# A change to a kernel

A Trainium2 kernel in raw Bass. Each change is traced through the code before it is run; then its result is given, and at the end why.

## The inputs

From the reference program:

~~~python
kernel_name = 'mk_flamingo_gated_d2_seqx_r8_6de8d7'
~~~

The reference program's inputs, by name, type and shape:

~~~text
x: float32 [16, 128, 256]
ctx_2048: float32 [16, 128, 256]
mask_Bx1x2048_fk1: float32 [16, 1, 256]
g_xattn: float32 [2]
g_ffn: float32 [2]
L0_xattn_time_decay: float32 [256]
L0_xattn_time_first: float32 [256]
L0_ffn_gate_w: float32 [704, 256]
L0_ffn_up_w: float32 [704, 256]
L0_ffn_down_w: float32 [256, 704]
L0_ffn_gate_s: float32 [704]
L0_ffn_up_s: float32 [704]
L0_ffn_down_s: float32 [256]
L1_xattn_Wq: float32 [128, 128]
L1_xattn_bq: float32 [128]
L1_xattn_Wk: float32 [128, 128]
L1_xattn_bk: float32 [128]
L1_xattn_Wv: float32 [128, 128]
L1_xattn_bv: float32 [128]
L1_ffn_Wg: float32 [256, 8]
L1_ffn_W1: float32 [8, 256, 352]
L1_ffn_W3: float32 [8, 256, 352]
L1_ffn_W2: float32 [8, 352, 256]
L1_ffn_sw1: float32 [256, 352]
L1_ffn_sw3: float32 [256, 352]
L1_ffn_sw2: float32 [352, 256]
~~~

## The kernel

This version passes the check below. Parts that the changes do not touch are left out, as marked.

~~~python
from contextlib import ExitStack
import concourse.bass as bass
from concourse import mybir
fp32 = mybir.dt.float32
bf16 = mybir.dt.bfloat16
u32 = mybir.dt.uint32
ALU = mybir.AluOpType
ACT = mybir.ActivationFunctionType
AX = mybir.AxisListType
P = 128
B, C = 16, 256
NG, GB = 4, 4
GT = GB * P
# ... lines 14 to 17 left out
NE, EH = 8, 352
NH = -(-EH // P)
CAP = B * P // NE
SLOTS = NE * CAP
ROW = C + 2
# ... lines 23 to 25 left out
def width(i, n):
    return min(P, n - i * P)
class Chain:
    def __init__(self, eng, sem, start=0):
        self.eng, self.sem, self.start, self.n = eng, sem, start, 0
    def do(self, ins):
        ins.then_inc(self.sem, 1)
        self.n += 1
        return self.n
    def wait(self, n=None):
        self.eng.wait_ge(self.sem, self.start + (self.n if n is None else n))
def flamingo_kernel(nc, x, ctx, mask, g_xattn, g_ffn, time_decay, time_first, gate_wT, up_wT, down_wT,
# ... lines 38 to 46 left out
    with ExitStack() as keep:
        def sb(name, shape, dt=fp32, where=keep):
            return where.enter_context(nc.sbuf_tensor(name, shape, dt))
        def sem(name, where=keep):
            return where.enter_context(nc.semaphore(name))
        psum = keep.enter_context(nc.psum_tensor("psum", [P, 8 * 512], fp32))
        bank = [psum[:, i * 512:(i + 1) * 512] for i in range(8)]
        X = sb("X", [P, B, C])
# ... lines 55 to 61 left out
        wsh1 = sb("wsh1", [P, 2, EH])
        wsh3 = sb("wsh3", [P, 2, EH])
        wsh2 = sb("wsh2", [P, NH, C])
# ... lines 65 to 71 left out
        zeros = sb("zeros", [P, 2 * (C + 1)])
        space_w = sb("space_w", [P, 4 * INTER + NI * C])
        space_a = sb("space_a", [P, 4, 2 * GT])
        gw = space_w[:, 0:2 * INTER].rearrange("p (h i) -> p h i", h=2)
        uw = space_w[:, 2 * INTER:4 * INTER].rearrange("p (h i) -> p h i", h=2)
        dw = space_w[:, 4 * INTER:].rearrange("p (i c) -> p i c", c=C)
        Z4 = space_w[:, 0:B * ROW].rearrange("p (b c) -> p b c", c=ROW)
        Z2 = space_a[:, 0, :].rearrange("p (b c) -> p b c", b=GB)
        ZT, TH, H1 = (space_a[:, i, :].rearrange("p (h t) -> p h t", h=2) for i in (1, 2, 3))
        ZT4 = space_a[:, :, :].rearrange("p a t -> p (a t)").rearrange("p (h t) -> p h t", h=2)
        stats4 = sb("stats4", [P, B, 6])
        mv4 = sb("mv4", [P, B, 2])
        veps4 = sb("veps4", [P, B])
        rstd4 = sb("rstd4", [P, B])
        m_ln = sem("m_ln")
        m_var = sem("m_var")
        m_rstd = sem("m_rstd")
# ... lines 89 to 94 stand in the diff
            eng.sem_inc(s_alone[{nc.sync: "sp", nc.vector: "dve", nc.tensor: "pe", nc.gpsimd: "pool"}[eng]], 1)
        def layer_norm_stats(ch, src, n, stats=stats, mv=mv, veps=veps):
            for i in range(n):
                last = ch.do(ch.eng.bn_stats(stats[:, i, :], src(i)))
            ch.wait(last)
            alone(ch.eng)
            for i in range(n):
                last = ch.do(ch.eng.bn_aggr(mv[:, i, :], stats[:, i, :]))
            ch.wait()
            return ch.eng.tensor_scalar(veps[:, 0:n], mv[:, 0:n, 1], EPS, None, ALU.add)
        def layer_norm_steps(ch, src, dst, n, s_var, s_rstd, nth):
            layer_norm_stats(ch, src, n).then_inc(s_var, 1)
            ch.eng.wait_ge(s_rstd, nth)
            for i in range(n):
                last = ch.eng.tensor_scalar(dst(i), src(i), mv[:, i, 0:1], rstd[:, i:i + 1],
                                            ALU.subtract, ALU.mult)
# ... lines 111 to 126 left out
                .then_inc(m_var, 1)
        def dve_normalise(dve, g):
            dve.wait_ge(m_rstd, g + 1)
            for t in range(GB * g, GB * (g + 1)):
                last = dve.tensor_scalar(Z4[:, t, 0:C], X[:, t, :], mv4[:, t, 0:1], rstd4[:, t:t + 1],
                                         ALU.subtract, ALU.mult)
            last.then_inc(m_z4, 1)
        def pool_power4(pool, g):
            pool.wait_ge(m_var, g + 1)
            pool.tensor_tensor(rstd4[:, GB * g:GB * (g + 1)], veps4[:, GB * g:GB * (g + 1)], neghalf[:, :],
                               ALU.pow).then_inc(m_rstd, 1)
        def pe_turn4(pe, g, h, to):
            pe.wait_ge(m_z4, g + 1)
            if g > 0:
                pe.wait_ge(m_zt, 2 * g + h - 1)
# ... lines 142 to 147 stand in the diff
        with ExitStack() as part:
            wkv = part.enter_context(ExitStack())
            def sbp(name, shape, dt=fp32):
                return sb(name, shape, dt, part)
            def sbw(name, shape, dt=fp32):
                return sb(name, shape, dt, wkv)
            def semp(name):
                return sem(name, part)
            at_one = []
            def primed(name):
                at_one.append(semp(name))
                return at_one[-1]
            hgs = sbp("hgs", [P, NI])
            hgu = sbp("hgu", [P, NI])
            HP = sbp("HP", [P, 8, GT])
# ... lines 163 to 165 left out
            G3 = NG - 1
# ... lines 167 to 175 left out
            CTX = sbw("CTX", [P, B, C])
            dsb = sbw("dsb", [P, C])
# ... lines 178 to 187 left out
            DEC = sbw("DEC", [P, 2, GT])
# ... lines 189 to 193 left out
            Z1 = sbw("Z1", [P, GB, C])
# ... lines 195 to 204 left out
            SA = sbw("SA", [P, 2, GT])
            SB = sbw("SB", [P, 2, GT])
            NUM = sbw("NUM", [P, 2, GT])
            DEN = sbw("DEN", [P, 2, GT])
            Y = sbw("Y", [P, 2, GT])
# ... lines 210 to 272 left out
            def later(count):
                return not isinstance(count, int) or count > 0
            def pe_wkv_in(pe, g, h, WB=WB):
                n = 2 * g + h
                before = 2 if n == 2 else 2 * n
# ... lines 278 to 281 left out
                if later(n - 1):
                    pe.wait_ge(s_exp, before)
# ... lines 284 to 288 left out
                if later(n - 1):
                    pe.wait_ge(s_pab, before)
# ... lines 291 to 294 left out
            def pe_keys_values(pe, u):
                j, side = divmod(u, 2)
                if u == 0:
                    pe.wait_ge(s_wkv, 32)
                if side == 0 and j % 2 == 0:
# ... lines 300 to 302 left out
                if side == 0:
# ... lines 304 to 311 left out
            def act_keys_values(act, u):
                j, side = divmod(u, 2)
                act.wait_ge(s_pr, u + 1)
                if side == 0:
# ... lines 316 to 361 left out
            def pe_wkv_out(pe, g, WB=WB):
                pe.wait_ge(s_y, 2 * g + 2)
                for k in range(2):
                    for b in range(2):
                        for h in range(2):
                            i = 2 * k + b
                            last = pe.transpose(WB[k][:, b * C + h * P:b * C + (h + 1) * P],
                                                Y[:, h, i * P:(i + 1) * P], ident[:])
                    last.then_inc(s_yT, 1)
            def dve_x1(dve, g, WB=WB):
                for k in range(2):
                    dve.wait_ge(s_yT, 2 * g + k + 1)
                    xs = X[:, bass.ds(GB * g + 2 * k, 2), :].rearrange("p b c -> p (b c)")
# ... lines 375 to 378 left out
            xt_tile = lambda g: (lambda i: X[:, bass.ds(GB * g + i, 1), :].rearrange("p b c -> p (b c)"))
            def dve_stats1(dve, ch, g):
                if isinstance(g, int) and g < 2:
# ... lines 382 to 424 left out
            HALF_T = GT // 2
            def pe_gu(pe, g, i, sides=(0, 1)):
                for side in sides:
                    if i == 0 and side == 0:
                        pe.wait_ge(s_zt, 2 * g + 2)
                    if i >= 2 and side == 0:
                        pe.wait_ge(s_h, 1 + NI * g + i - 1)
                    to, w = bank[2 * (i % 2) + side], (gw, uw)[side]
# ... lines 433 to 439 left out
                    last.then_inc((s_gate, s_gu)[side], 1)
            def columns(i):
                return slice(0, HALF_T if i == NI - 1 else GT)
# ... lines 443 to 446 left out
            def dve_h1(dve, ch, g, i):
                n = columns(i)
                dve.wait_ge(s_th, NI * g + i + 1)
                ch.do(dve.scalar_tensor_tensor(out=H1[:, i % 2, n], in0=TH[:, i % 2, n], scalar=1.0,
                                               in1=bank[2 * (i % 2)][:, n], op0=ALU.add, op1=ALU.mult))
            def dve_h(dve, ch, g, i):
# ... lines 453 to 457 left out
                dve.scalar_tensor_tensor(out=HP[:, i, n], in0=H1[:, i % 2, n], scalar=hgu[:, i:i + 1],
                                         in1=bank[2 * (i % 2) + 1][:, n], op0=ALU.mult,
                                         op1=ALU.mult).then_inc(s_h, 1)
            def pe_down(pe, g, j, DB, between=None):
# ... lines 462 to 464 left out
                to = [DB[f][:, j * C:(j + 1) * C] for f in range(2)]
# ... lines 466 to 478 left out
            def dve_x2(dve, g, DB, ks=(0, 1)):
                for k in ks:
                    dve.wait_ge(s_dn, 1 + 2 * g + k + 1)
                    xs = X[:, bass.ds(GB * g + 2 * k, 2), :].rearrange("p b c -> p (b c)")
                    dve.scalar_tensor_tensor(out=xs, in0=DB[k][:, :], scalar=tg[:, 2:3], in1=xs,
                                             op0=ALU.mult, op1=ALU.add).then_inc(s_x2, 1)
            def xb(b):
                return X[:, bass.ds(b, 1), :].rearrange("p b c -> p (b c)")
# ... lines 487 to 491 left out
            def dve_z3(dve, b):
                dve.wait_ge(a_rstd, b // GB + 1 if isinstance(b, int) else NG)
                if later(b):
                    dve.wait_ge(a_proj, b)
                dve.tensor_scalar(Z3[:], xb(b), mv3[:, bass.ds(b, 1), 0], rstd3[:, bass.ds(b, 1)], ALU.subtract, ALU.mult).then_inc(a_z3, 1)
# ... lines 497 to 512 left out
            def pool_keys(pool, g, k):
# ... lines 514 to 517 left out
                pool.tensor_tensor(QK[:, T:2 * T], KR[:, bass.ds(b, 1), :].rearrange("p b t -> p (b t)"), MB[:, k, :], ALU.mult)
# ... lines 519 to 529 left out
            def sp_mask(sp, g, k):
                sp.dma_start(MB[:, k, :], mask[bass.ds(GB * g + k, 1), :].broadcast_to([P, T])).then_inc(a_cx[k], 16)
            def sp_store(sp, g, k):
# ... lines 533 to 535 left out
                to = stack_scr[bass.ds(b, 1), :, 0:6 * P, :].rearrange("o q (r c) t -> (o c) q r t", c=P)
                for side, block, parts in ((0, 0, (0, 3)), (1, 0, (3, 6)), (0, 3, (0, 2)), (1, 3, (4, 6)),
                                           (0, 5, (0, 1)), (1, 5, (5, 6))):
                    lo, hi = parts
                    dst, src = to[:, side, block:block + hi - lo, :], PARTS[:, lo:hi, :]
# ... lines 541 to 552 left out
            def dve_one_of_last(dve, ch, i):
                if i < GB:
                    ch.do(dve.bn_stats(stats3[:, i, :], X[:, GB * G3 + i, :]))
# ... lines 556 to 558 left out
                for t in range(GB):
                    ch.do(dve.bn_aggr(mv3[:, GB * G3 + t, :], stats3[:, t, :]))
                ch.wait()
                dve.tensor_scalar(veps3[:, GB * G3:B], mv3[:, GB * G3:B, 1], EPS, None, ALU.add).then_inc(a_var, 1)
# ... lines 563 to 569 left out
            with nc.Block() as block:
                @block.sync
                def _(sp):
                    for primed_sem in at_one:
                        sp.sem_inc(primed_sem, 1)
                    def load_x(g, landed=s_x):
                        sp.dma_start(X[:, bass.ds(GB * g, GB), :], xt[:, bass.ds(GB * g, GB), :]).then_inc(landed, 16)
# ... lines 577 to 608 left out
                    for dst, src in ((wgt[:, :, 0:NE], Wg.rearrange("(h p) e -> p h e", p=P)),
                                     (wsh1[:, :, :], sw1.rearrange("(h p) e -> p h e", p=P)),
                                     (wsh3[:, :, :], sw3.rearrange("(h p) e -> p h e", p=P)),
                                     (wsh2[:, 0:2, :], sw2[0:2 * P, :].rearrange("(i p) c -> p i c", p=P)),
                                     (wsh2[0:EH - 2 * P, 2, :], sw2[2 * P:EH, :])):
# ... lines 614 to 618 left out
                    def mask_rows(side, lo, hi):
                        return stack_scr[:, side, (48 + lo) * HEADS:(48 + hi) * HEADS, :]
# ... lines 621 to 640 left out
                def _(act):
# ... lines 642 to 680 left out
                    with act.Fori(0, NG - 2) as g:
# ... lines 682 to 685 left out
                def _(pool):
# ... lines 687 to 708 left out
                    pool.tensor_tensor(dw[:, :, :], dw[:, :, :], dsb[:, :].unsqueeze(1).broadcast_to([P, NI, C]),
# ... lines 710 to 734 left out
                    with pool.Fori(0, NG - 2) as g:
# ... lines 736 to 738 left out
                def _(pe):
# ... lines 740 to 755 left out
                    def pe_group(g, last):
# ... lines 757 to 773 left out
                        if last:
                            pe_gu(pe, G3, 0)
                            pe.wait_ge(s_x2, 1 + 2 * G3)
# ... lines 777 to 780 left out
                def _(dve):
                    ch = Chain(dve, s_dvech)
# ... lines 783 to 821 left out
                    before = ch.n
                    ln3 = Chain(dve, s_ln3)
# ... lines 824 to 851 left out
                    with dve.Fori(0, NG - 2) as g:
                        dve_group(Chain(dve, s_dvech, before + CH1 * g), g, False)
                    before += CH1 * (NG - 2)
                    dve_group(Chain(dve, s_dvech, before), NG - 2, True)
                    after_wkv.append(before + CH1_LAST)
# ... lines 857 to 859 left out
            with ExitStack() as att:
                def sbp(name, shape, dt=fp32):
                    return sb(name, shape, dt, att)
                def semp(name):
                    return sem(name, att)
# ... lines 865 to 951 left out
                def pe_both(pe, to_score, to_turn, p):
                    i, st = p // 2, p % 2
                    for n, half in ((2 * p, 1), (2 * p + 1, 0)):
                        to = SBK3[THIRDS[n]]
                        if first(GB * to_turn[0] + to_turn[1]) and p == 0:
                            pe.wait_ge(s_x2, 1 + 2 * G3 + n + 1)
# ... lines 958 to 992 left out
                def pool_z3(pool, pch, b):
                    pool.wait_ge(a_rstd, b // GB + 1 if isinstance(b, int) else NG)
                    pool.wait_ge(a_proj, b)
                    pch.do(pool.tensor_tensor(Z3[:], xb(b), mv3[:, bass.ds(b, 1), 0].broadcast_to([P, T]), ALU.subtract))
                    pch.wait()
                    pool.tensor_tensor(Z3[:], Z3[:], rstd3[:, bass.ds(b, 1)].broadcast_to([P, T]), ALU.mult).then_inc(a_z3, 1)
# ... lines 999 to 1010 left out
                def dve_y(dve, ch, b):
                    ch.wait()
                    for tt in range(2):
                        x = slice(HEADS * tt, HEADS * (tt + 1))
                        last = dve.scalar_tensor_tensor(
                            out=YA[:, tt, :].rearrange("p (x d) -> p x d", d=HD), in0=yt[:, x, 0:HD],
                            scalar=maskG[:, tt, bass.ds(b, 1)],
# ... lines 1018 to 1042 left out
                def pool_vp(pool, pch, g, k):
# ... lines 1044 to 1046 left out
                    pch.do(pool.tensor_tensor(VF[:, :, :], VR[:, bass.ds(b, 1), :, :].rearrange("p b s c -> p (b s) c"),
# ... lines 1048 to 1051 left out
                    for i in range(2):
                        last = pool.tensor_tensor(by_parity(VP[:, k, :, :, 2 * HD * i:2 * HD * i + HD], i),
                                                  by_parity(VF[:, :, :].rearrange("p s (h d) -> p s h d", d=HD), i),
                                                  maskT[:, :, bass.ds(b, 1)].unsqueeze(3).broadcast_to([P, 2, HALF, HD]), ALU.mult)
# ... lines 1056 to 1071 left out
                def sp_fill(sp, g, k):
# ... lines 1073 to 1078 left out
                    scr = stack_scr[bass.ds(b, 1), :, :, :].rearrange("o q (r f h) t -> f (o r) q (h t)", f=2, h=HALF)
# ... lines 1080 to 1095 left out
                def tail(b, p):
                    return 8 * (b - (B - 2)) + p if isinstance(b, int) and b >= B - 2 else None
                def first(b):
                    return isinstance(b, int) and b == 0
                def there(b, ahead=0):
                    return not isinstance(b, int) or 0 <= b + ahead < B
                FIRST_B = 3
                def turns(eng, slot, ch, sem_, per_batch):
                    for b in range(FIRST_B):
                        for p in range(8):
                            slot(ch, 0, b, p)
                    after = ch.n if ch else 0
                    group = lambda g: Chain(eng, sem_, after + per_batch * GB * g) if ch else None
                    with eng.Fori(0, NG - 2) as g:
                        ch_g = group(g)
                        for k in range(FIRST_B, FIRST_B + GB):
                            for p in range(8):
                                slot(ch_g, *at(g, 0, k), p)
                    ch_g = group(NG - 2)
                    for b in range(FIRST_B + GB * (NG - 2), B):
                        for p in range(8):
                            slot(ch_g, *divmod(b, GB), p)
                    for p in range(8):
                        slot(ch_g, NG, 0, p)
# ... lines 1120 to 1125 stand in the diff
                    def _(sp):
                        for b in range(AHEAD_V):
                            if b > 0:
                                sp_store(sp, 0, b)
                            sp_fill(sp, 0, b)
                            if b == 0:
                                sp.wait_ge(a_masked, 1)
                                alone(sp)
                                sp_mask(sp, 1, 0)
                        sp_max_store(sp, 0, 0)
                        sp_max_fill(sp, 0, 0)
                        sp_store(sp, 0, AHEAD_V)
                        def sp_batch(g, k):
                            b = GB * g + k
                            if there(b, 1):
                                sp_max_store(sp, *at(g, k, 1))
# ... lines 1142 to 1153 left out
                        with sp.Fori(0, NG - 2) as g:
# ... lines 1155 to 1159 left out
                    def _(act):
                        for i in range(NI):
                            act_tanh(act, G3, i)
# ... lines 1163 to 1176 left out
                        def slot(_, g, k, p):
# ... lines 1178 to 1182 left out
                            if p == 0 and not first(b) and there(b, AHEAD_Q):
# ... lines 1184 to 1190 left out
                    def _(pool):
                        pch = Chain(pool, a_pool)
# ... lines 1193 to 1211 left out
                        def slot(pch, g, k, p):
                            b = GB * g + k
                            if tail(b, p) in range(LN4, LN4 + G3):
# ... lines 1215 to 1219 left out
                            if p == 3 and isinstance(b, int) and b == 2:
                                pool_power3(pool, G3)
# ... lines 1222 to 1229 left out
                    def _(pe):
# ... lines 1231 to 1242 left out
                        for i in range(1, NI):
                            for side in range(2):
                                pe_gu(pe, G3, i, (side,))
# ... lines 1246 to 1250 left out
                        for j in range(2):
                            pe_down(pe, G3, j, DB, pair)
# ... lines 1253 to 1255 left out
                        def slot(_, g, k, p):
# ... lines 1257 to 1270 left out
                            if i > 0 and there(b):
                                pe_pv(pe, g, k, i - 1, st)
                            elif p == 0 and there(b, -1):
                                pe_pv(pe, *at(g, k, -1), 3, st)
                            if p == 3 and there(b, -1):
                                if there(b, 1):
                                    pe.wait_ge(a_nm, b + 2)
                                else:
                                    pe.wait_ge(a_x3, b - 1)
                                pe_yT(pe, b - 1)
                            if p == 5 and there(b, -1):
                                pe_yo(pe, b - 1)
                            if p == 7 and there(b, AHEAD_Z):
                                if first(b):
                                    pe.wait_ge(a_nm, 2)
# ... lines 1286 to 1291 stand in the diff
                    @block.vector
                    def _(dve):
                        fch = Chain(dve, s_dvech, after_wkv[0])
                        ln4 = Chain(dve, m_ln)
                        ch = Chain(dve, a_dve)
                        ln3 = Chain(dve, s_ln3, after_ln3[0])
                        def reduces(b, lo, hi):
                            for h in range(lo, hi):
                                dve_reduce(dve, 0, b, h, PRO)
                        for i in range(NI):
                            if i > 1:
                                reduces(0, 4 * (i - 2), 4 * (i - 2) + 2)
                            dve_h1(dve, fch, G3, i)
                            dve_h(dve, fch, G3, i)
                            if i > 1:
# ... lines 1307 to 1314 left out
                        dve_x2(dve, G3, DB)
                        dve.wait_ge(a_mg, 1)
                        def slot(ch, g, k, p):
# ... lines 1318 to 1322 left out
                            if isinstance(b, int) and 8 * b + p in LAST_STATS:
# ... lines 1324 to 1330 left out
                            if tail(b, p) in range(LN4, LN4 + G3):
                                dve_statistics(ln4, tail(b, p) - LN4)
                            if tail(b, p) in range(LN4 + 1, LN4 + 1 + G3):
                                dve_normalise(dve, tail(b, p) - LN4 - 1)
                            if tail(b, p) in range(TURN4, TURN4 + 2 * G3):
                                dve_turn4(dve, *divmod(tail(b, p) - TURN4, 2), SBK[(tail(b, p) - TURN4) % 2])
                        turns(dve, slot, ch, a_dve, 1)
        with ExitStack() as part:
            def sbp(name, shape, dt=fp32):
                return sb(name, shape, dt, part)
            def semp(name):
                return sem(name, part)
# ... lines 1343 to 1346 left out
            LT = sbp("LT", [P, GT])
# ... lines 1348 to 1359 left out
            nth = sbp("nth", [P, B])
            spill = sbp("spill", [P, B])
            key = sbp("key", [P, B, NE])
            kmax = sbp("kmax", [P, B])
            OH = sbp("OH", [P, B, NE])
            OHB = sbp("OHB", [P, NE, B], bf16)
            tri = sbp("tri", [P, P], bf16)
            ones = sbp("ones", [P, P], bf16)
            carry = sbp("carry", [P, NE, B])
            INC = sbp("INC", [P, NE, B])
            TOT = sbp("TOT", [P, NE, B])
            POS = sbp("POS", [P, NE, B])
            pos = sbp("pos", [P, B])
            keepm = sbp("keepm", [P, B])
            flat = sbp("flat", [P, B])
            flat_u = sbp("flat_u", [P, B], u32)
            TH = sbp("THs", [P, NH, GT])
            H1 = sbp("H1s", [P, NH, GT])
            HS = sbp("HS", [P, NH, GT])
            WE1 = sbp("WE1", [P, 2, 2, EH])
            WE3 = sbp("WE3", [P, 2, 2, EH])
            WE2 = sbp("WE2", [P, 2, NH, C])
            XD = sbp("XD", [P, 2, 2, ROW])
            to_u = sbp("to_u", [P, NE, 2], u32)
            to_g = sbp("to_g", [P, NE, 2])
            XT = sbp("XT", [P, 2, 2, CAP])
            HE = sbp("HE", [P, NH, CAP])
            OE = sbp("OE", [P, 2, 2, C])
            m_pool = semp("m_pool")
            m_dve = semp("m_dve")
            m_lg = semp("m_lg")
            m_lt = semp("m_lt")
            m_lb = semp("m_lb")
            m_lx = semp("m_lx")
            m_ex = semp("m_ex")
            m_oh = semp("m_oh")
            m_cum = semp("m_cum")
# ... lines 1397 to 1405 stand in the diff
            e_xd = [semp(f"e_xd{s}") for s in range(2)]
            e_xT = semp("e_xT")
            e_xt = semp("e_xt")
            e_gu = semp("e_gu")
            e_th = semp("e_th")
            e_h = semp("e_h")
            e_dn = primed("e_dn")
            e_oe = primed("e_oe")
            e_sc = [semp(f"e_sc{s}") for s in range(2)]
            m_id = semp("m_id")
            m_stored = semp("m_stored")
            flat2 = lambda t: t[:, :, :].rearrange("p a b -> p (a b)")
            with nc.Block() as block:
                @block.sync
                def _(sp):
                    for primed_sem in at_one:
                        sp.sem_inc(primed_sem, 1)
                    def load_w13(e, s):
                        for dst, src in ((WE1[:, s, :, :], W1), (WE3[:, s, :, :], W3)):
                            sp.dma_start(dst, src[bass.ds(e, 1), :, :].rearrange("e (h p) i -> p (e h) i", p=P))\
                              .then_inc(e_w[s], 16)
                    def load_w2(e, s):
                        sp.dma_start(WE2[:, s, 0:2, :], W2[bass.ds(e, 1), 0:2 * P, :]
                                     .rearrange("e (i p) c -> p (e i) c", p=P)).then_inc(e_w[s], 16)
                        sp.dma_start(WE2[0:EH - 2 * P, s, 2, :], W2[bass.ds(e, 1), 2 * P:EH, :]
                                     .rearrange("e p c -> (e p) c")).then_inc(e_w[s], 16)
                    def load_tokens(e, s):
                        sp.dma_start(XD[:, s, :, :], dispatched[bass.ds(CAP * e, CAP), :]
# ... lines 1434 to 1443 left out
                    with sp.Fori(0, NE // 2 - 1) as e2:
                        for s in range(2):
# ... lines 1446 to 1451 left out
                            sp.wait_ge(e_gu, NH * e + NH)
# ... lines 1453 to 1461 left out
                def _(pool):
# ... lines 1463 to 1470 left out
                    pool.tensor_copy(Z4[:, :, C], tok[:]).then_inc(m_pool, 1)
# ... lines 1472 to 1475 left out
                    for t in range(B):
                        pool.indirect_dma_start(out=dispatched, out_offset=bass.IndirectOffsetOnAxis(ap=flat_u[:, t:t + 1], axis=0),
                                                in_=Z4[:, t, :], in_offset=None).then_inc(m_scat, 16)
                    pool.wait_ge(m_stored, 16 * NG)
                    for e in range(NE):
                        s = e % 2
                        for a in range(2):
                            pool.wait_ge(e_oe, 1 + 2 * e + a + 1)
                            alone(pool)
                            pool.indirect_dma_start(out=out_rows, out_offset=bass.IndirectOffsetOnAxis(ap=to_u[:, e, a:a + 1], axis=0),
                                                    in_=OE[:, s, a, :], in_offset=None, compute_op=ALU.add).then_inc(e_sc[s], 16)
                @block.scalar
                def _(act):
                    def tanh_shared(g, i, first=False):
                        m = width(i, EH)
                        act.wait_ge(m_gu, NH * g + i + 1)
# ... lines 1492 to 1505 stand in the diff
                        act.wait_ge(e_xT, e + 1)
                        act.activation(XT[:, s, :, :].rearrange("p h t -> p (h t)"), bank[4], ACT.Copy).then_inc(e_xt, 1)
                    def tanh_expert(e, i, first=False):
                        m = width(i, EH)
                        act.wait_ge(e_gu, NH * e + i + 1)
                        if not first:
                            act.wait_ge(e_h, NH * (e - 1) + i + 1)
                        act.activation(TH[0:m, i, 0:CAP], bank[i][0:m, 0:CAP], ACT.Tanh, scale=0.5).then_inc(e_th, 1)
                    def result(e):
                        s = e % 2
                        act.wait_ge(m_id, 2 * (e + 1))
                        if e >= 2:
                            act.wait_ge(e_sc[s], 2 * 16 * (e // 2))
                        for a in range(2):
                            act.wait_ge(e_dn, 1 + 2 * e + a + 1)
                            act.activation(OE[:, s, a, :], bank[6 + a][:, 0:C], ACT.Copy,
                                           scale=to_g[:, e, a:a + 1]).then_inc(e_oe, 1)
                    act.wait_ge(m_h, NH * NG)
                    turn_tokens(0, 0)
                    for i in range(NH):
                        tanh_expert(0, i, first=True)
                    turn_tokens(1, 1)
                    for e in range(NE - 1):
                        tanh_expert(e + 1, 0)
                        result(e)
                        tanh_expert(e + 1, 1)
                        if e + 2 < NE:
                            turn_tokens(e + 2, e % 2)
                        tanh_expert(e + 1, 2)
# ... lines 1535 to 1549 stand in the diff
                            for b in range(2):
                                t = 2 * k + b
                                for i in range(NH):
                                    if t == 0 and i in (0, NH - 1):
                                        pe.wait_ge(m_h, NH * g + (NH - 1 if i == 0 else NH))
                                    m = width(i, EH)
# ... lines 1556 to 1591 stand in the diff
                        pe.wait_ge(e_xd[s], 16 * (e2 + 1))
                        if not isinstance(e, int) or e > 0:
                            pe.wait_ge(e_xt, e)
                        for h in range(2):
                            for a in range(2):
                                last = pe.transpose(bank[4][:, h * CAP + a * P:h * CAP + (a + 1) * P],
                                                    XD[:, s, a, h * P:(h + 1) * P], ident[:])
                        last.then_inc(e_xT, 1)
                    def gu_expert(e2, s, i, first=False):
                        e = 2 * e2 + s
                        m = width(i, EH)
                        if i == 0:
                            pe.wait_ge(e_xt, e + 1)
                            pe.wait_ge(e_w[s], 64 * (e2 + 1))
                        if not first:
                            pe.wait_ge(e_h, NH * (e - 1) + i + 1)
# ... lines 1608 to 1612 left out
                    def down_expert(e, s):
                        pe.wait_ge(e_oe, 1 + 2 * e)
                        for a in range(2):
                            for i in range(NH):
                                if a == 0 and i in (0, NH - 1):
                                    pe.wait_ge(e_h, NH * e + (NH - 1 if i == 0 else NH))
                                m = width(i, EH)
                                last = pe.matmul(bank[6 + a][:, 0:C], HE[0:m, i, a * P:(a + 1) * P],
                                                 WE2[0:m, s, i, :], start=(i == 0), stop=(i == NH - 1))
                            last.then_inc(e_dn, 1)
                    turn_tokens(0, 0)
                    for i in range(NH):
                        gu_expert(0, 0, i, first=True)
# ... lines 1626 to 1632 left out
                        gu_expert(*ahead, 1)
                        if not last:
                            turn_tokens(e2 + 1, s)
                        gu_expert(*ahead, 2)
                    with pe.Fori(0, NE // 2 - 1) as e2:
                        for s in range(2):
                            step(e2, s)
                    step(NE // 2 - 1, 0, last=True)
                    down_expert(NE - 1, 1)
                @block.vector
                def _(dve):
                    ch = Chain(dve, m_dve)
                    def hidden_shared(ch, g, i):
                        m = width(i, EH)
                        dve.wait_ge(m_th, NH * g + i + 1)
                        ch.do(dve.scalar_tensor_tensor(out=H1[0:m, i, :], in0=TH[0:m, i, :], scalar=1.0,
                                                       in1=bank[2 * i][0:m, :], op0=ALU.add, op1=ALU.mult))
                        ch.wait()
# ... lines 1651 to 1661 stand in the diff
                    ch.do(dve.tensor_copy(L[:, :, :].rearrange("p (g b) e -> p b g e", g=NG),
                                          bank[7].rearrange("p (b g c) -> p b g c", b=GB, g=NG)[:, :, :, 0:NE]))
                    ch.wait()
                    ch.do(dve.tensor_reduce(mxl[:], L[:], axis=AX.X, op=ALU.max))
                    ch.wait()
                    dve.tensor_tensor(LX[:], L[:], over_e(mxl), ALU.subtract).then_inc(m_lx, 1)
                    ch.do(dve.tensor_tensor(key[:], L[:], over_e(mxl), ALU.is_equal))
                    ch.wait()
                    dve.wait_ge(m_pool, 9)
                    ch.do(dve.tensor_tensor(key[:], key[:], revf[:], ALU.mult))
                    ch.wait()
                    ch.do(dve.tensor_reduce(kmax[:], key[:], axis=AX.X, op=ALU.max))
                    ch.wait()
                    ch.do(dve.tensor_tensor(OH[:], key[:], over_e(kmax), ALU.is_equal))
                    ch.wait()
                    dve.tensor_copy(OHB[:].rearrange("p e b -> p b e"), OH[:]).then_inc(m_oh, 1)
                    dve.wait_ge(m_ex, 1)
                    ch.do(dve.tensor_reduce(sml[:], LX[:], axis=AX.X, op=ALU.add))
                    ch.wait()
                    ch.do(dve.reciprocal(gate[:], sml[:]))
                    dve.wait_ge(m_cum, 1)
                    ch.do(dve.tensor_copy(flat2(TOT), bank[6][:, NE * B:2 * NE * B]))
                    ch.wait()
                    ch.do(dve.tensor_tensor_scan(out=flat2(INC), data0=flat2(carry), data1=flat2(TOT), initial=0.0,
                                                 op0=ALU.mult, op1=ALU.add))
                    ch.wait()
                    ch.do(dve.tensor_tensor(flat2(POS), flat2(INC), flat2(TOT), ALU.subtract))
                    ch.wait()
# ... lines 1690 to 1696 stand in the diff
                    ch.wait()
                    ch.do(dve.tensor_scalar(keepm[:], pos[:], float(CAP), None, ALU.is_lt))
                    ch.do(dve.tensor_scalar(cnt[:], INC[:, :, B - 1], float(CAP), None, ALU.min))
                    ch.do(dve.tensor_scalar(over[:, :, :], POS[:, :, :], float(CAP), 0.0, ALU.subtract, ALU.max))
                    ch.wait()
                    ch.do(dve.tensor_scalar(room[:], cnt[:], -1.0, float(CAP), ALU.mult, ALU.add))
                    ch.do(dve.tensor_reduce(nth[:], over[:, :, :].rearrange("p e b -> p b e"), axis=AX.X, op=ALU.add))
                    ch.wait()
                    ch.do(dve.tensor_tensor_scan(out=upto[:], data0=carry[:, 0, 1:1 + NE], data1=room[:], initial=0.0,
                                                 op0=ALU.mult, op1=ALU.add))
                    ch.wait()
                    ch.do(dve.tensor_tensor(upto[:], upto[:], room[:], ALU.subtract))
                    ch.wait()
                    by_e = lambda v: v[:, :].unsqueeze(1).broadcast_to([P, B, NE])
                    ch.do(dve.tensor_tensor(key[:], by_e(upto), over_e(nth), ALU.is_le))
# ... lines 1712 to 1719 left out
                    ch.do(dve.tensor_tensor(flat[:], flat[:], pos[:], ALU.add))
                    ch.wait()
                    ch.do(dve.tensor_tensor(flat[:], flat[:], spill[:], ALU.subtract))
                    ch.wait()
                    ch.do(dve.tensor_tensor(flat[:], flat[:], keepm[:], ALU.mult))
                    ch.wait()
                    ch.do(dve.tensor_tensor(flat[:], flat[:], spill[:], ALU.add))
                    ch.wait()
                    dve.tensor_copy(flat_u[:], flat[:]).then_inc(m_flat, 1)
                    ch.do(dve.tensor_tensor(gate[:], gate[:], keepm[:], ALU.mult))
                    ch.wait()
                    dve.tensor_scalar(Z4[:, :, C + 1], gate[:], tg[:, 3:4], None, ALU.mult).then_inc(m_flat, 1)
                    def add_shared(g):
                        for k in range(2):
                            dve.wait_ge(m_dn, 1 + 2 * g + k + 1)
# ... lines 1735 to 1748 stand in the diff
                        ch.do(dve.scalar_tensor_tensor(out=H1[0:m, i, 0:CAP], in0=TH[0:m, i, 0:CAP], scalar=1.0,
                                                       in1=bank[i][0:m, 0:CAP], op0=ALU.add, op1=ALU.mult))
                        if i == 0:
                            dve.wait_ge(e_dn, 1 + 2 * e)
                        ch.wait()
                        dve.scalar_tensor_tensor(out=HE[0:m, i, :], in0=H1[0:m, i, 0:CAP], scalar=0.5,
                                                 in1=bank[i][0:m, CAP:2 * CAP], op0=ALU.mult, op1=ALU.mult).then_inc(e_h, 1)
                    ch = Chain(dve, m_dve, before)
                    for e in range(NE):
                        s = e % 2
                        dve.wait_ge(e_xd[s], 16 * (e // 2 + 1))
                        dve.tensor_copy(to_u[:, e, :], XD[:, s, :, C]).then_inc(m_id, 1)
                        dve.tensor_copy(to_g[:, e, :], XD[:, s, :, C + 1]).then_inc(m_id, 1)
                        for i in range(NH):
                            hidden_expert(ch, e, i)
def kernel(**inputs):
# ... lines 1765 to 1788 left out
    args.append(nc.dram_tensor("out_x", (B, P, C), fp32, kind="ExternalOutput").ap())
# ... lines 1790 to 1792 left out
~~~

## The check

Each version is built for the chip and then run in the instruction-level simulator with its race detector on. The run must end, and the outputs must be finite and agree with the reference within bounds. A version can fail by a data race, a semaphore race, a deadlock, NaN or inf, wrong values, a read of memory that it has not written, or a refusal by the build. The simulator fills memory that was never written with NaN and refuses most reads of bytes that still belong to an earlier tile.

## Change 1, to the kernel above

~~~diff
--- before.py
+++ after.py
@@ -89,6 +89,8 @@
         m_z4 = sem("m_z4")
         m_z4T = sem("m_z4T")
         m_zt = sem("m_zt")
+        m_gu = sem("m_gu")
+        m_h = sem("m_h")
         s_late = sem("s_late")
         s_alone = {e: sem(f"s_alone_{e}") for e in ("sp", "dve", "pe", "pool")}
         def alone(eng):
@@ -142,6 +144,15 @@
             for b in range(GB):
                 last = pe.transpose(to[:, b * P:(b + 1) * P], Z4[:, GB * g + b, h * P:(h + 1) * P], ident[:])
             last.then_inc(m_z4T, 1)
+        def gu_shared(pe, g, i, side, first=False):
+            m = width(i, EH)
+            if not first and side == 0:
+                pe.wait_ge(m_h, NH * (g - 1) + i + 1)
+            for h in range(2):
+                last = pe.matmul(bank[2 * i + side][0:m, :], (wsh1, wsh3)[side][:, h, i * P:i * P + m],
+                                 ZT4[:, h, bass.ds(GT * g, GT)], start=(h == 0), stop=(h == 1))
+            if side == 1:
+                last.then_inc(m_gu, 1)
         def dve_turn4(dve, g, h, to):
             dve.wait_ge(m_z4T, 2 * g + h + 1)
             dve.tensor_copy(ZT4[:, h, GT * g:GT * (g + 1)], to).then_inc(m_zt, 1)
@@ -1120,6 +1131,7 @@
                 PRO = [bank[4], bank[5], bank[6]]
                 DB = [bank[0], bank[1]]
                 LN4, TURN4 = 3, 9
+                SHARED = {(B - 1, 7): [(0, 0)], (B, 0): [(0, 1)], (B, 1): [(1, 0), (1, 1)], (B, 4): [(2, 0)]}
                 LAST_STATS = [2, 4, 10, 12, 18]
                 with nc.Block() as block:
                     @block.sync
@@ -1286,6 +1298,11 @@
                                 else:
                                     pe.wait_ge(a_x3, b)
                                 pe_proj_q(pe, *at(g, k, AHEAD_Z))
+                            if isinstance(b, int) and (b, p) in SHARED:
+                                if (b, p) == (B - 1, 7):
+                                    pe.wait_ge(m_zt, 2 * G3)
+                                for piece, side in SHARED[(b, p)]:
+                                    gu_shared(pe, 0, piece, side, first=True)
                             if tail(b, p) in range(TURN4, TURN4 + 2 * G3):
                                 pe_turn4(pe, *divmod(tail(b, p) - TURN4, 2), SBK[(tail(b, p) - TURN4) % 2])
                         turns(pe, slot, None, None, 0)
@@ -1397,9 +1414,7 @@
             m_pos = semp("m_pos")
             m_flat = semp("m_flat")
             m_scat = semp("m_scat")
-            m_gu = semp("m_gu")
             m_th = semp("m_th")
-            m_h = semp("m_h")
             m_dn = primed("m_dn")
             m_xs = primed("m_xs")
             e_w = [semp(f"e_w{s}") for s in range(2)]
@@ -1492,14 +1507,16 @@
                         if not first:
                             act.wait_ge(m_h, NH * (g - 1) + i + 1)
                         act.activation(TH[0:m, i, :], bank[2 * i][0:m, :], ACT.Tanh, scale=0.5).then_inc(m_th, 1)
-                    tanh_shared(0, 0, first=True)
-                    tanh_shared(0, 1, first=True)
+                    for i in range(NH):
+                        tanh_shared(0, i, first=True)
+                    tanh_shared(1, 0)
                     act.wait_ge(m_lg, 1)
                     act.activation(LT[:], bank[6], ACT.Copy).then_inc(m_lt, 1)
                     act.wait_ge(m_lx, 1)
                     act.activation(flat2(LX), flat2(LX), ACT.Exp).then_inc(m_ex, 1)
-                    tanh_shared(0, 2, first=True)
-                    with act.Fori(1, NG) as g:
+                    tanh_shared(1, 1)
+                    tanh_shared(1, 2)
+                    with act.Fori(2, NG) as g:
                         for i in range(NH):
                             tanh_shared(g, i)
                     def turn_tokens(e, s):
@@ -1535,15 +1552,6 @@
                     result(NE - 1)
                 @block.tensor
                 def _(pe):
-                    def gu_shared(g, i, side, first=False):
-                        m = width(i, EH)
-                        if not first and side == 0:
-                            pe.wait_ge(m_h, NH * (g - 1) + i + 1)
-                        for h in range(2):
-                            last = pe.matmul(bank[2 * i + side][0:m, :], (wsh1, wsh3)[side][:, h, i * P:i * P + m],
-                                             ZT4[:, h, bass.ds(GT * g, GT)], start=(h == 0), stop=(h == 1))
-                        if side == 1:
-                            last.then_inc(m_gu, 1)
                     def down_shared(g):
                         pe.wait_ge(m_xs, 1 + 2 * g)
                         for k in range(2):
@@ -1556,36 +1564,38 @@
                                     last = pe.matmul(bank[6 + k][:, b * C:(b + 1) * C], HS[0:m, i, t * P:(t + 1) * P],
                                                      wsh2[0:m, i, :], start=(i == 0), stop=(i == NH - 1))
                             last.then_inc(m_dn, 1)
+                    gu_shared(pe, 0, 2, 1, first=True)
                     for side in range(2):
-                        gu_shared(0, 0, side, first=True)
+                        gu_shared(pe, 1, 0, side)
                     for h in range(2):
                         pe_turn4(pe, NG - 1, h, bank[6 + h])
-                    for side in range(2):
-                        gu_shared(0, 1, side, first=True)
                     pe.wait_ge(m_zt, 2 * NG)
                     for h in range(2):
                         for g in range(NG):
                             last = pe.matmul(bank[6][32 * g:32 * g + 32, :], wgt[:, h, :], ZT4[:, h, GT * g:GT * (g + 1)],
                                              start=(h == 0), stop=(h == 1))
                     last.then_inc(m_lg, 1)
-                    gu_shared(0, 2, 0, first=True)
+                    gu_shared(pe, 1, 1, 0)
                     pe.wait_ge(m_lt, 1)
                     for b in range(GB):
                         last = pe.transpose(bank[7][:, b * P:(b + 1) * P], LT[:, b * P:(b + 1) * P], ident[:])
                     last.then_inc(m_lb, 1)
-                    gu_shared(0, 2, 1, first=True)
+                    gu_shared(pe, 1, 1, 1)
+                    gu_shared(pe, 1, 2, 0)
                     pe.wait_ge(m_oh, 1)
                     pe.wait_ge(m_pool, 9)
                     pe.matmul(bank[6][:, 0:NE * B], tri[:], flat2(OHB), start=True, stop=True)
                     pe.matmul(bank[6][:, NE * B:2 * NE * B], ones[:], flat2(OHB), start=True, stop=True).then_inc(m_cum, 1)
-                    with pe.Fori(0, NG - 1) as g:
+                    gu_shared(pe, 1, 2, 1)
+                    pe.wait_ge(m_pos, 1)
+                    down_shared(0)
+                    with pe.Fori(1, NG - 1) as g:
                         for side in range(2):
-                            gu_shared(g + 1, 0, side)
-                        pe.wait_ge(m_pos, 1)
+                            gu_shared(pe, g + 1, 0, side)
                         down_shared(g)
                         for i in range(1, NH):
                             for side in range(2):
-                                gu_shared(g + 1, i, side)
+                                gu_shared(pe, g + 1, i, side)
                     down_shared(NG - 1)
                     def turn_tokens(e2, s):
                         e = 2 * e2 + s
@@ -1651,11 +1661,12 @@
                         dve.scalar_tensor_tensor(out=HS[0:m, i, :], in0=H1[0:m, i, :], scalar=0.5,
                                                  in1=bank[2 * i + 1][0:m, :], op0=ALU.mult, op1=ALU.mult).then_inc(m_h, 1)
                     dve_statistics(Chain(dve, m_ln, (NG - 1) * 2 * GB), NG - 1)
+                    hidden_shared(ch, 0, 0)
                     dve_normalise(dve, NG - 1)
-                    hidden_shared(ch, 0, 0)
                     for h in range(2):
                         dve_turn4(dve, NG - 1, h, bank[6 + h])
                     hidden_shared(ch, 0, 1)
+                    hidden_shared(ch, 0, 2)
                     dve.wait_ge(m_pool, 9)
                     over_e = lambda v: v[:, :].unsqueeze(2).broadcast_to([P, B, NE])
                     dve.wait_ge(m_lb, 1)
@@ -1690,7 +1701,7 @@
                     ch.do(dve.tensor_tensor(flat2(POS), flat2(POS), bank[6][:, 0:NE * B], ALU.add))
                     ch.wait()
                     dve.sem_inc(m_pos, 1)
-                    hidden_shared(ch, 0, 2)
+                    hidden_shared(ch, 1, 0)
                     ch.do(dve.tensor_tensor(key[:], OH[:], POS[:].rearrange("p e b -> p b e"), ALU.mult))
                     ch.wait()
                     ch.do(dve.tensor_reduce(pos[:], key[:], axis=AX.X, op=ALU.add))
@@ -1735,14 +1746,17 @@
                             xs = X[:, bass.ds(GB * g + 2 * k, 2), :].rearrange("p b c -> p (b c)")
                             dve.scalar_tensor_tensor(out=xs, in0=bank[6 + k], scalar=tg[:, 3:4], in1=xs,
                                                      op0=ALU.mult, op1=ALU.add).then_inc(m_xs, 1)
+                    add_shared(0)
+                    for i in range(1, NH):
+                        hidden_shared(ch, 1, i)
                     before = ch.n
-                    with dve.Fori(0, NG - 1) as g:
-                        ch = Chain(dve, m_dve, before + NH * g)
+                    with dve.Fori(1, NG - 1) as g:
+                        ch = Chain(dve, m_dve, before + NH * (g - 1))
                         add_shared(g)
                         for i in range(NH):
                             hidden_shared(ch, g + 1, i)
                     add_shared(NG - 1)
-                    before += NH * (NG - 1)
+                    before += NH * (NG - 2)
                     def hidden_expert(ch, e, i):
                         m = width(i, EH)
                         dve.wait_ge(e_th, NH * e + i + 1)
~~~

### Trace

1. The hunks, in the diff's order.
- 89: `m_gu` and `m_h` move to the outer scope.
- 142: `gu_shared` moves out and takes `pe`. It writes `bank[2 * i + side]` and reads `wsh1`/`wsh3` and `ZT4`.
- 1120 and 1286: `SHARED` runs group 0's (0,0), (0,1), (1,0), (1,1), (2,0) at the end of the attention block, on banks 0 to 4.
- 1397: the inner `m_gu` and `m_h` go.
- 1492: ScalarE runs tanh (0,0..2), (1,0), the `LT` copy, `Exp`, (1,1), (1,2), then groups 2 and 3.
- 1535 and 1556: TensorE runs (0,2,1), all of group 1's pieces, `down_shared(0)` after `m_pos`, then a loop over g = 1, 2.
- 1651 and 1690: VectorE runs hidden (0,0), normalise, turn, (0,1), (0,2), and later (1,0) right after `m_pos`.
- 1735: `add_shared(0)`, hidden (1,1) and (1,2), then a loop over g = 1, 2 with new counts.

2. Do the moved semaphores count correctly? `m_gu` rises once per side 1. In the attention block that is (0,0,1) and (1,0... as piece 1, side 1), giving 2. In the next block (0,2,1) gives 3, (1,0,1) gives 4, (1,1,1) gives 5 and (1,2,1) gives 6. Tanh (g, i) waits for `NH * g + i + 1`, so tanh (1,0) waits for 4 and tanh (1,2) for 6. The counts agree.

3. Is `ZT4` of group 0 ready for the early matmuls? Slot (15,7) waits `m_zt` for `2 * G3` = 6. `dve_turn4` increments `m_zt` twice for each of groups 0, 1 and 2, and the turns occupy tail slots 9 to 14, that is (15,1) to (15,6). They precede slot (15,7) on TensorE, so the wait can be met. Group 0's halves come from increments 1 and 2, so the data has landed.

4. Are banks 0 to 4 free at (15,7) to (16,4)? The definitions of `SBK`, `SBK3` and `THIRDS` and the bodies of `pe_pv`, `pe_yT` and `pe_yo` are left out, as is the wait for the `wsh1`/`wsh3` loads. The printed lines cannot settle either point, and nothing rests on them below.

5. Could the new order on the queues deadlock?
- TensorE issues (0,2,1), then (1,0,0), which waits `m_h` ≥ 1. VectorE's hidden (0,0) comes straight after its statistics and needs `m_th` ≥ 1, which ScalarE gives from `m_gu` ≥ 1.
- `pe_turn4(3, h)` waits `m_z4` ≥ 4, from the normalise that follows hidden (0,0).
- (1,1,0) waits `m_h` ≥ 2 and (1,2,0) waits `m_h` ≥ 3. Hidden (0,1) and (0,2) stand before VectorE's `m_lb` wait and need tanh 2 and 3, which need `m_gu` 2 and 3.
- ScalarE's tanh (1,0) needs `m_gu` ≥ 4 and `m_h` ≥ 1, both met before `m_lg`.
- VectorE gives `m_oh`, TensorE gives `m_cum`, and VectorE gives `m_pos`. Tanh (1,1) and (1,2) follow `Exp`, whose `m_lx` comes before `m_oh`. No cycle appears.

6. Are banks 0 to 5 reused safely within group 1? (1,0,0) overwrites bank 0 after `m_h` ≥ 1. That increment sits on the `HS` write of hidden (0,0), which follows the bank 0 read through `ch.wait()` and itself reads bank 1. Tanh (0,0) read bank 0 before `m_th` 1, which hidden (0,0) awaited. (1,1) and (1,2) are covered the same way by 2 and 3. `TH[:, 0]` is overwritten by tanh (1,0) after `m_h` ≥ 1. These accesses are ordered.

7. Who else uses `HS`? `HS = sbp("HS", [P, NH, GT])` holds one group: index i names a piece, and no index names a group. `hidden_shared` writes it with `out=HS[0:m, i, :]`, and its only waits are `m_th` and its own chain. `down_shared(g)` reads `HS[0:m, i, t * P:(t + 1) * P]` for all t and i. Before the change, hidden of group g + 1 always followed `add_shared(g)`, whose `dve.wait_ge(m_dn, 1 + 2 * g + k + 1)` shows that the down matmuls of group g have ended. That wait protected the single buffer.

8. Is that protection kept for the moved piece? After the change VectorE runs `dve.sem_inc(m_pos, 1)`, then `hidden_shared(ch, 1, 0)`, and only much later `add_shared(0)`. Hidden (1,0) waits `m_th` ≥ 4, which tanh (1,0) gives before the `m_lg` wait, so it is already met. It then writes `H1[:, 0, :]`, waits for its chain, and writes all 512 columns of `HS[:, 0, :]` with group 1's values.

9. Where is TensorE by then? It waits `m_pos` ≥ 1 and then starts `down_shared(0)`. That waits `m_xs` ≥ 1 (primed) and `m_h` ≥ 2, then reads `HS[:, 0, 0:128]` for t = 0. It waits `m_h` ≥ 3 at i = 2, and later reads `HS[:, 0, 128:256]`, then the columns for t = 2 and 3. `m_h` is 3 from group 0 alone. The first read can only come after `m_pos`, and the VectorE write also follows `m_pos` on its own queue.

10. Does any other edge order the two? From TensorE back to VectorE, the first later signal is `m_dn`, which VectorE awaits only in `add_shared(0)`, after the write. From VectorE to TensorE, `down_shared(0)` asks for `m_h` 2 and 3, not 4. The architecture page of the Trainium skill says that engines run in parallel and meet only through semaphores. The write of `HS[:, 0, :]` and the four reads per output are therefore unordered, and group 0's `HS[0]` may be replaced before it is used.

11. The remaining pieces. Hidden (1,1) and (1,2) follow `add_shared(0)`, which awaits `m_dn` 2 and 3, so they are covered. The loop chain starts at `before + NH * (g - 1)`, g = 1 at `before`, g = 2 at `before + 3`, and ends at `before + NH * (NG - 2)` = +6. The counts agree. `gu_shared(pe, 2, 0, 0)` waits `m_h` ≥ 4 and tanh (2,0) waits `m_gu` ≥ 7, both reachable.

12. The finding stands on every schedule: one `HS` slice, written by VectorE for group 1 while TensorE has still to read group 0 from it, with only a common predecessor (`m_pos`). The race detector should report it before the output values are compared. The unseen bank use of step 4 could at most add an earlier conflict. The forecast is a data race on `HS[:, 0, :]`.

Verdict before the run: it fails with a data race (chance of passing: 4 in 100).

### Result

The version failed with a data race.

~~~text
RaceCondition: Single-core race (core 0)
WRITE(HS) without proper synchronization with prior op READ(HS) which is PE instruction #2113, but this WRITE is only synchronized with PE instructions through #2110.
Prior Instruction I-6905 :  PE Matmult wait:S[m_h]>=2 out=[dt.float32@psum_set+3072:[[4096, 128], [1, 256]]] in=[dt.float32@wsh2_set:[[768, 128], [1, 256]], dt.float32@HS_set:[[1536, 128], [1, 128]]] start_tensor_calc=True stop_tensor_calc=False tile_size=(128, 128) tile_position=(0, 0) 
Current Instruction I-7248 : DVE TensorScalarPtr wait:S[m_dve]>=16 out=[dt.float32@HS_set:[[1536, 128], [1, 512]]] in=[dt.float32@H1s_set:[[1536, 128], [1, 512]], 0.5, dt.float32@psum_set+512:[[4096, 128], [1, 512]]] op0=AluOpType.mult reverse0=False op1=AluOpType.mult reverse1=False apply_transpose=False is_tensor_scalar_addr=False is_scalar_tensor_tensor=True is_tensor_tensor_scan=False negate_second_output=False  update:S[m_h]++1
~~~

## Trying a fix

Steps 7 to 10 found it: PE #2113, in bank 6 at +3072 under `m_h` >= 2, is `down_shared(0)`; the DVE write is hidden (1,0). That write must follow `add_shared(0)`; moving it there spares the `m_flat` work an `m_dn` stall.

~~~diff
--- before.py
+++ after.py
@@ -1702,5 +1702,4 @@
                     ch.wait()
                     dve.sem_inc(m_pos, 1)
-                    hidden_shared(ch, 1, 0)
                     ch.do(dve.tensor_tensor(key[:], OH[:], POS[:].rearrange("p e b -> p b e"), ALU.mult))
                     ch.wait()
@@ -1748,5 +1747,5 @@
                                                      op0=ALU.mult, op1=ALU.add).then_inc(m_xs, 1)
                     add_shared(0)
-                    for i in range(1, NH):
+                    for i in range(NH):
                         hidden_shared(ch, 1, i)
                     before = ch.n
~~~

`add_shared(0)` waits for `m_dn` 2 and 3, so every group 0 read of `HS` ends before hidden (1,0) writes. `down_shared(0)` needs only `m_h` 3 and `m_pos`, so no cycle arises; the later waits for `m_h` 4 are still met. The chain total at `before` is unchanged. The remaining risk is a second fault in later code or in lines left out. Chance of passing: 88 in 100.

The patched version passed the check.

The run confirms the cause and shows no second fault; the patched version was not run on a chip. The patch cures the fault, giving up hidden (1,0) right after `m_pos`. The forecast's "needs only `m_h` 3 and `m_pos`" leaves out `pe.wait_ge(m_xs, 1 + 2 * g)`, already met by the primed 1. The write need not follow `add_shared(0)` itself, as the try says: a wait for `m_dn` >= 3 before the old call would also order the accesses; untested.

## Why change 1 failed

The rule is the message's: a write needs synchronization with the prior read. In the version before the change, the place after `dve.sem_inc(m_pos, 1)` held `hidden_shared(ch, 0, 2)`, a piece of the same group, and the `m_dn` waits protected `HS`.

On a chip the values could go wrong too: the architecture page calls unsynced concurrent access a real hazard. Not run there.

The trace in hindsight. The forecast was right. Steps 7 to 10 decided it. Step 10 is false in "the four reads per output": each of the four outputs of `down_shared(0)` reads piece 0 once, so there are four such reads in all. Steps 7 to 9 hold. Step 4 rested on left-out lines, the bank users and the weight loads; the patched version keeps the `SHARED` pieces as change 1 placed them and passed, so the check found no conflict there.

To carry over. When a change moves the producer of the next group ahead of the wait that showed the previous group's consumer was done, check whether the buffer has an index for the group, and find the semaphore that orders the overwrite after the old reads.
